# A change to a kernel

A Trainium2 kernel in raw Bass. Each change is traced through the code before it is run; then its result is given, and at the end why.

## The inputs

From the reference program:

~~~python
kernel_name = 'mk_cond_seq_d4_seqx_r8_7e983a'
~~~

The reference program's inputs, by name, type and shape:

~~~text
x: float32 [32, 32, 128]
itok_B_0_15: int32 [32]
itok_B_34_63: int32 [32]
fside_Bx16xSxS_0: float32 [32, 16, 32, 32]
itok_B_0_7: int32 [32]
condB_gatescore: float32 [32]
mask_Bx1xSxS_bk0: bool [32, 1, 32, 32]
L0_cond_down_W: float32 [32, 128]
L0_cond_down_b: float32 [32]
L0_cond_up_W: float32 [128, 32]
L0_cond_up_b: float32 [128]
L0_cond_expert_W: float32 [16, 32, 32]
L0_cond_expert_b: float32 [16, 32]
L0_cond_domain_emb: float32 [16, 32]
L0_cond_ln_gamma: float32 [128]
L0_cond_ln_beta: float32 [128]
L1_cond_W_ada: float32 [128, 256]
L1_cond_b_ada: float32 [256]
L1_cond_Wq: float32 [128, 128]
L1_cond_bq: float32 [128]
L1_cond_Wk: float32 [128, 128]
L1_cond_bk: float32 [128]
L1_cond_Wv: float32 [128, 128]
L1_cond_bv: float32 [128]
L1_cond_Wo: float32 [128, 128]
L1_cond_bo: float32 [128]
L1_cond_W1: float32 [128, 512]
L1_cond_b1: float32 [512]
L1_cond_W2: float32 [512, 128]
L1_cond_b2: float32 [128]
L1_cond_g2: float32 [128]
L1_cond_beta2: float32 [128]
L2_cond_Wi: float32 [8, 128, 512]
L2_cond_bi: float32 [8, 512]
L2_cond_Wo: float32 [8, 512, 128]
L2_cond_bo: float32 [8, 128]
L2_cond_gamma: float32 [8, 128]
L2_cond_beta: float32 [8, 128]
L3_cond_Wq: float32 [128, 128]
L3_cond_bq: float32 [128]
L3_cond_Wk: float32 [128, 128]
L3_cond_bk: float32 [128]
L3_cond_Wv: float32 [128, 128]
L3_cond_bv: float32 [128]
L3_cond_Wo: float32 [128, 128]
L3_cond_bo: float32 [128]
L3_cond_W1: float32 [128, 512]
L3_cond_b1: float32 [512]
L3_cond_W2: float32 [512, 128]
L3_cond_b2: float32 [128]
L3_cond_gamma1: float32 [128]
L3_cond_beta1: float32 [128]
L3_cond_gamma2: float32 [128]
L3_cond_beta2: float32 [128]
~~~

## The kernel

This version passes the check below. Parts that the changes do not touch are left out, as marked.

~~~python
import math
from contextlib import ExitStack
import concourse.bass as bass
from concourse import mybir
F32 = mybir.dt.float32
I32 = mybir.dt.int32
U8 = mybir.dt.uint8
BF16 = mybir.dt.bfloat16
ALU = mybir.AluOpType
ACT = mybir.ActivationFunctionType
AX = mybir.AxisListType
P = 128
B, S, D = 32, 32, 128
NB = P // S
NT = B // NB
J = 2
NU = NT // J
NS = J * NB
TOK = J * P
H, DH = 16, 8
HG = 4
H4 = H // HG
A = 32
E0, E2 = 16, 8
FF = 512
C = FF // P
VW = H4 * DH + H4
SLOTS = 2
W_SLOTS = 6
EPS = 1e-5
EPS2 = 1e-12
NEG = -1e30
TWO_PI = 2 * math.pi
PI_A = 6.28125
PI_B = 0.00193500518798828125
PI_C = TWO_PI - PI_A - PI_B
ROUND = 1.5 * 2.0**23
WARM_UP = 36
COLS = [
# ... lines 40 to 44 left out
COL = {}
# ... lines 46 to 49 left out
NCOL = _at
(C_DOWN_B, C_FREQ, C_PHASE, C_IOTA, C_BV1, C_G2, C_BETA2, C_BV3, C_G31, C_B31, C_G32, C_B32) = range(12)
C_B1_1, C_B1_3 = 12, 16
ROWS = ["g0", "be0", "bqkv1", "bk1", "bv1", "bo1", "b21", "bqkv3", "bk3", "bv3", "bo3", "b23"]
ROW = {n: i * D for i, n in enumerate(ROWS)}
BIAS = {n: i * D for i, n in enumerate(["bq1", "bk1", "bo1", "b21", "bq3", "bk3", "bo3", "b23"])}
N_ROW = len(BIAS) * D
BIAS.update({"bi": N_ROW, "bo2": N_ROW + FF, "gb2": N_ROW + FF + D})
N_BIAS = N_ROW + FF + 3 * D
SPLIT = 3 * 32
CH = 64
AT_EOUT = E2 * FF // CH
AT_ROW = AT_EOUT + E2 * 3 * D // CH
STEPS = """
w_oh0  dve  1600 -    ;
w_ang  dve  2015 -    ;
w_oh2  dve  1150 -    ;
w_ohx  dve  1700 -    ; w_oh2
w_hm   pool 200  -    ;
w_pre  pool 700  -    ;
w_neg  pool 500  -    ;
w_tb   dve  1700 -    ;
w_bc   sp   1500/100 - ; w_tb
w_be   sp   3000/100 - ; w_tb
w_t3   sp   500/3000 - ;
w_silu act  2000 silu ; w_ang
w_sel  pe   2100 -    ; w_oh0
w_selc dve  1300 -    ; w_sel
w_emb  pe   860  -    ; w_silu w_selc
w_embc dve  550  -    ; w_emb
ada    act  900/600 -    ; w_embc@0
fs     sp   500/2000 -    ;
wla    sp   5600/6000 -    ; w_oh2@0
wlb    sp   5600/6000 -    ;
down   pe   450  -    ;
gelu0  act  400  gelu ; down
expert pe   700  -    ; gelu0 w_selc@0
ebias  dve  410  -    ; expert
up     pe   450  -    ; ebias
res0   dve  410  -    ; up
stat_a dve  930  -    ; res0
rstd_a act  560  ln   ; stat_a
norm_a pool 920  -    ; rstd_a
aff_a  pool 1320 -    ; norm_a
stat_b dve  930  -    ; aff_a
rstd_b act  560  ln   ; stat_b
norm_b pool 920  -    ; rstd_b
aff_b  pool 1320 -    ; norm_b ada
tr_b   pe   220  -    ; aff_b
ev_b   act  410  -    ; tr_b
k1     pe   560  -    ; ev_b w_bc@0 w_ohx@0
qv1    pe   1500 -    ; ev_b w_bc@0 w_ohx@0
kex1   dve  1220 -    ; k1 w_hm@0
evqv1  act  620  -    ; qv1
vbd1   pool 1850 -    ; evqv1
sc1    pe   1500 -    ; evqv1 kex1 w_neg@0
sb1    dve  1210 -    ; sc1 fs
mx1    dve  1210 -    ; sb1
sub1   pool 1850 -    ; mx1
exp1   act  1060 ln   ; sub1
pt1    pe   870  -    ; exp1
evpt1  act  1060 -    ; pt1
ctx1   pe   1000 -    ; evpt1 vbd1 w_pre@0
cn1    dve  800  -    ; ctx1
ct1    pe   220  -    ; cn1
evct1  act  500  -    ; ct1
wo1    pe   560  -    ; evct1
res1   dve  410  -    ; wo1
stat_c dve  930  -    ; res1
rstd_c act  560  ln   ; stat_c
norm_c pool 920  -    ; rstd_c
tr_c   pe   220  -    ; norm_c
ev_c   act  590  -    ; tr_c
ff1    pe   1710 -    ; ev_c
act1   act  2000 gas  ; ff1
fo1    pe   1850 -    ; act1
res2   dve  410  -    ; fo1
tr_d   pe   220  -    ; res2
ev_d   act  410  -    ; tr_d
e1     pe   2200 -    ; ev_d wla wlb w_be@0
gelu2  act  1060 gelu ; e1
et     pe   870  -    ; gelu2
evet   dve  1210 -    ; et
e2     pe   1900 -    ; evet
res3   dve  410  -    ; e2
stat_e dve  930  -    ; res3
gb     pe   250  -    ; res3
rstd_e act  560  ln   ; stat_e
norm_e pool 920  -    ; rstd_e
aff_e  dve  820  -    ; norm_e gb
stat_f dve  930  -    ; aff_e
rstd_f act  560  ln   ; stat_f
norm_f pool 920  -    ; rstd_f
tr_f   pe   220  -    ; norm_f
ev_f   act  590  -    ; tr_f
k3     pe   560  -    ; ev_f
qv3    pe   1500 -    ; ev_f
kex3   dve  1220 -    ; k3
evqv3  act  620  -    ; qv3
vbd3   pool 1850 -    ; evqv3
sc3    pe   1500 -    ; evqv3 kex3
mx3    dve  1210 -    ; sc3
sub3   dve  1210 -    ; mx3
exp3   act  1060 ln   ; sub3
pt3    pe   870  -    ; exp3
evpt3  act  1060 -    ; pt3
ctx3   pe   1000 -    ; evpt3 vbd3
cn3    dve  800  -    ; ctx3
ct3    pe   220  -    ; cn3
evct3  act  500  -    ; ct3
wo3    pe   560  -    ; evct3
res4   dve  410  -    ; wo3
stat_g dve  930  -    ; res4
dx     pool 660  -    ; res4
rstd_g act  560  ln   ; stat_g
norm_g pool 920  -    ; rstd_g
tr_g   pe   220  -    ; norm_g
ev_g   act  590  -    ; tr_g
ff3    pe   1710 -    ; ev_g
act3   act  2000 gelu ; ff3
fo3    pe   1850 -    ; act3
qx     pool 1600 -    ; dx
# ... lines 172 to 174 left out
STEP = {}
# ... lines 176 to 179 left out
    STEP[_name] = (_engine, _ns[0], _ns[-1] if len(_ns) > 1 else 0, _table, _deps.split())
DRAIN = {"down": "gelu0", "expert": "ebias", "up": "res0", "tr_b": "ev_b", "k1": "kex1", "qv1": "evqv1",
         "sc1": "sb1", "pt1": "evpt1", "ctx1": "cn1", "ct1": "evct1", "wo1": "res1", "tr_c": "ev_c", "ff1": "act1",
         "fo1": "res2", "tr_d": "ev_d", "e1": "gelu2", "et": "evet", "e2": "res3", "gb": "aff_e", "tr_f": "ev_f",
         "k3": "kex3", "qv3": "evqv3", "sc3": "sub3", "pt3": "evpt3", "ctx3": "cn3", "ct3": "evct3", "wo3": "res4",
         "tr_g": "ev_g", "ff3": "act3", "fo3": "fin"}
PAIRS = {"sc1", "sc3", "pt1", "pt3", "ff1", "ff3", "e1", "et"}
SLOT_USES = {
# ... lines 188 to 193 left out
    "sc": [("sb1", ["pt1"]), ("sub3", ["pt3"])],
# ... lines 195 to 197 left out
TRANSFERS = {"ada": J, "fs": 1}
RINGS = {"fm": 2, "qv": 2}
BANKS = 8
ONCE = [n for n in STEP if n.startswith("w_")]
BANK_SEL, BANK_ONCE = (5, 6), 7
ONCE_BANKS = {5: "w_selc", 6: "w_selc", 7: "w_embc"}
ONCE_SLOTS = {("sc", 0): ("w_embc", 0), ("kex", 0): ("expert", NU - 1), ("hg", 0): ("aff_b", NU // 2 - 1),
              ("hg", 1): ("aff_b", NU - 1)}
BEHIND = {"wlb": ("wla", 0), "wla": ("wlb", 1)}
LOADED_NS = {"w_oh0": 3200, "w_ang": 3400, "w_oh2": 4500, "w_hm": 3500, "w_pre": 3500, "w_neg": 9000, "w_sel": 5200,
             "down": 5000, "res0": 7000, "aff_a": 8000, "w_emb": 9000, "w_tb": 7000, "w_t3": 20000, "wla": 6000,
             "k1": 11000, "expert": 6000}
PRESETS = 4
SIGNAL = 260
DMA_NS = 2000
TABLE_NS = 1300
TABLE_BIAS = 2500
GROUP_NS = 3000
START_NS = 8000
def slot(buf, u):
    if buf in ("wexp_a", "wexp_b"):
        return "wexp", (u * J + (buf == "wexp_b")) % W_SLOTS
    return buf, u % RINGS.get(buf, SLOTS)
def plan():
    succ = {n: [] for n in STEP}
    for n, (_, _, _, _, deps) in STEP.items():
# ... lines 224 to 226 left out
    tail = {}
    for n in reversed(list(STEP)):
        _, ns, land, _, _ = STEP[n]
        tail[n] = ns + land + SIGNAL + max([tail[m] for m in succ[n]], default=0)
# ... lines 231 to 234 left out
    rank = {(n, t): tail[n] - GROUP_NS * t for n in STEP for t in range(NU)}
    end = {}
    owner = {b: ([reader], 0) for b, reader in ONCE_BANKS.items()}
    owner.update({s: ([reader], t) for s, (reader, t) in ONCE_SLOTS.items()})
    bank_of, previous, started, issued, order = {}, {}, {}, {}, []
    left = {e: [(n, t) for n in STEP for t in range(1 if n in ONCE else NU) if STEP[n][0] == e] for e in
            ("pe", "dve", "act", "pool", "sp")}
    free = {e: 0 for e in left}
# ... lines 243 to 245 left out
    def freed(what):
        if what not in owner:
            return 0
        readers, t = owner[what]
        times = [end.get((r, t)) for r in readers]
        return None if None in times else max(times)
    def open_bank(n, at):
        found = []
        if n in PAIRS:
            for i in range(0, BANKS, 2):
                x, y = freed(i), freed(i + 1)
                if x is not None and y is not None:
                    found.append((max(x, y, at), 0, max(x, y), i))
        else:
            for i in range(BANKS):
                x, y = freed(i), freed(i ^ 1)
                if x is not None:
                    found.append((max(x, at), y is not None and y <= at, x, i))
        return min(found, default=None)
    while any(left.values()):
        choice = None
        for e, steps in left.items():
            able, seen = [], set()
            for n, t in steps:
# ... lines 270 to 284 left out
                at = max([free[e], LOADED_NS.get(n, 0)] + [x + SIGNAL for x in inputs + freed_at])
                bank = None
                if n in DRAIN:
                    taken = open_bank(n, at - SIGNAL)
# ... lines 289 to 291 left out
                    at = max(at, taken[2] + SIGNAL)
# ... lines 293 to 300 left out
        e, (at, n, t, bank, switch) = choice
        _, ns, land, tab, _ = STEP[n]
# ... lines 303 to 306 left out
        free[e] = at + ns + TABLE_NS * switch
        end[n, t] = issued[n, t] = free[e]
# ... lines 309 to 314 left out
        before = []
# ... lines 316 to 325 left out
WINDOW = {"act": 500, "dve": 200, "pe": 50}
ORDER, BANK_OF, PREVIOUS, PLANNED, ENDS = plan()
def build(nc, a, out):
    ctx = ExitStack()
    with ctx:
        def sb(name, shape, dt=F32):
            return ctx.enter_context(nc.sbuf_tensor(name, shape, dt))
        def sem(name):
            return ctx.enter_context(nc.semaphore(name))
        ps = ctx.enter_context(nc.psum_tensor("ps", [P, BANKS, 512], F32))
        tab = sb("tab", [P, NCOL])
# ... lines 337 to 343 left out
        mask_neg = sb("mask_neg", [P, NT, S], BF16)
        causal_neg = sb("causal_neg", [P, S], BF16)
        ident_bf = sb("ident_bf", [P, P], BF16)
# ... lines 347 to 352 left out
        def col(name, lo=0, n=None):
            at, w = COL[name]
            return tab[:, at + lo:at + lo + (w if n is None else n)]
        def cvec(i, parts=P):
            at = COL["cvec"][0] + i
            return tab[0:parts, at:at + 1]
        def bias_rows(name, n=D):
            return bias[:, BIAS[name]:BIAS[name] + n]
        def chosen(lo, n):
            return ohx[:].rearrange("r b s -> r (b s)")[:, lo:lo + n]
        ident = col("ident")
# ... lines 364 to 368 left out
        emb = sb("emb", [B, 2 * D])
# ... lines 370 to 373 left out
        x_in = sb("x_in", [P, NT, D])
        res = sb("res", [P, NT, D])
        resb = sb("resb", [P, NT, D])
        nrm = sb("nrm", [P, NT, D])
# ... lines 378 to 381 left out
        mv = sb("mv", [P, NT, 2])
        lnv = sb("lnv", [P, NT])
        rstd = sb("rstd", [P, NT])
        mx = sb("mx", [P, NU, HG * J * H4])
        rsum = sb("rsum", [P, NU, J * H])
        fm = sb("fm", [P, RINGS["fm"], J, HG, P])
        qv = sb("qv", [P, RINGS["qv"], 2, TOK])
        kex = sb("kex", [P, SLOTS, NS, H4, S])
        vbd = sb("vbd", [P, SLOTS, NS * HG, VW])
        sc = sb("sc", [P, SLOTS, HG, J, P])
        pt = sb("pt", [P, SLOTS, HG, J, P])
        hg = sb("hg", [P, SLOTS, C, J, P])
        wexp = sb("wexp", [P, W_SLOTS, NB, 2 * FF])
# ... lines 395 to 398 left out
        adav = hg[:].rearrange("p k c j q -> p (k c j q)").rearrange("p (t n) -> p t n", n=2 * D)
        cx = nrm
        cxt = xt
        done = {name: sem("done_" + name) for name in STEP if STEP[name][0] != "sp" and name not in TRANSFERS}
        loaded = {n: sem("loaded_" + n) for n in
                  ("xt0", "xt1", "x0", "x1", "small", "ident", "tab_ada", "tab1", "tab3", "rows", "experts0", "idx0",
                   "idx1", "idx2", "up33", "ada_b", "bias", "bias_c", "bias_e", "gate", "mask")}
        landed = {n: [sem(f"landed_{n}_{k}") for k in range(slots)] for n, slots in (("ada", NU), ("fs", RINGS["fm"]))}
# ... lines 407 to 413 left out
        half_done = sem("half_done")
        stored = sem("stored")
        def arrived(eng, name, u):
            if name in ("wla", "wlb"):
                for b in range(NB):
                    eng.wait_ge(wl_landed[b], 16 * (u * J + (name == "wlb") + 1))
                return
            k = u % len(landed[name])
            eng.wait_ge(landed[name][k], 16 * TRANSFERS[name] * (u // len(landed[name]) + 1))
        def one(name, u):
            return ps[:, BANK_OF[name, u], :]
        def two(name, u):
            at = BANK_OF[name, u]
            return ps[:, at:at + 2, :].rearrange("p b n -> p (b n)")
        def reuse(eng, name, u):
            for reader, ru in PREVIOUS[name, u]:
                eng.wait_ge(done[reader], ru + 1)
        block = ctx.enter_context(nc.Block())
        @block.sync
        def _(sp):
# ... lines 434 to 456 left out
            for name, engine, u in ORDER:
# ... lines 458 to 461 left out
                if name == "w_t3":
                    sp.dma_start(tab[:, t3:NCOL], a["tab"][:, t3:NCOL]).then_inc(loaded["tab3"], 16)
                elif name == "fs":
                    k = u % RINGS["fm"]
                    sp.dma_start(fm[:, k].rearrange("p j g q -> p j (g q)"),
                                 a["fside"][u * J:(u + 1) * J].rearrange("t p n -> p t n")
                                 ).then_inc(landed["fs"][k], 16)
                elif name in ("wla", "wlb"):
                    t = u * J + (name == "wlb")
# ... lines 471 to 504 left out
        def _(pe):
# ... lines 506 to 508 left out
            halves = [0]
            def transpose(dst, src):
                return pe.transpose(dst, src, ident)
            for name, engine, u in ORDER:
# ... lines 513 to 592 left out
                elif name in ("sc1", "sc3"):
                    pe.wait_ge(done["evqv" + layer], u + 1)
                    pe.wait_ge(done["kex" + layer], u + 1)
                    if u == 0:
                        pe.wait_ge(done["w_neg"], 1)
                    for half in range(2):
                        for g in (half, half + 2):
                            if layer == "1":
                                masked = mask_neg[:, u * J:(u + 1) * J, None, :].broadcast_to([P, J, H4, S])
                            else:
                                masked = causal_neg[:, None, None, :].broadcast_to([P, J, H4, S])
                            pe.matmul(o[:, g * TOK:(g + 1) * TOK].rearrange("p (j h s) -> p j h s", j=J, h=H4),
                                      ident_bf[:], masked, start=True, stop=False)
                        if half:
                            mm.then_inc(half_done, 1)
                            halves[0] += 1
                            pe.wait_ge(half_done, halves[0])
                        for j in range(J):
                            for b in range(NB):
                                for g in (half, half + 2):
                                    i = j * NB + b
                                    mm = pe.matmul(
                                        o[b * S:(b + 1) * S, g * TOK + j * P:g * TOK + (j + 1) * P],
                                        qv[g * S:(g + 1) * S, u % RINGS["qv"], 0, i * S:(i + 1) * S],
                                        kex[g * S:(g + 1) * S, k, i].rearrange("p h s -> p (h s)"),
                                        start=False, stop=(j == J - 1), tile_position=(g * S, b * S))
# ... lines 619 to 690 left out
                elif name == "gb":
                    for j in range(J):
                        mm = pe.matmul(o[:, j * 2 * D:(j + 1) * 2 * D], chosen(u * TOK + j * P, P),
                                       bias_rows("gb2", 2 * D), start=True, stop=True)
                mm.then_inc(done[name], 1)
        @block.scalar
        def _(act):
            chain = [0]
            def link(ins):
                chain[0] += 1
                ins.then_inc(achain, 1)
                act.wait_ge(achain, chain[0])
            def spread(name, parts, n):
                return bass.AP(a[name].tensor, 0, [[0, parts], [1, n]])
# ... lines 705 to 712 left out
            for name, engine, u in ORDER:
# ... lines 714 to 720 left out
                if name == "w_silu":
                    act.wait_ge(done["w_ang"], 1)
                    link(act.activation(silu_t[:], ang[:, 0, :], ACT.Sin))
                    ins = act.activation(silu_t[:], silu_t[:], ACT.Silu)
                    table[0] = "silu"
                elif name == "ada":
                    if u == 0:
                        act.wait_ge(done["w_embc"], 1)
                    for t in range(u * J, (u + 1) * J):
                        act.dma_start(adav[:, t, :], emb[t * NB:(t + 1) * NB, None, :].broadcast_to([NB, S, 2 * D])
                                      ).then_inc(landed["ada"][u], 16)
                    continue
                elif name == "gelu0":
                    act.wait_ge(done["down"], u + 1)
                    table[0] = "gelu"
                    ins = act.activation(hid[:, tl, :].rearrange("p j s -> p (j s)"), one("down", u)[0:A, 0:TOK],
# ... lines 737 to 787 left out
        def _(dve):
            chain = [0]
            def link(ins):
                chain[0] += 1
                ins.then_inc(dchain, 1)
                dve.wait_ge(dchain, chain[0])
# ... lines 794 to 798 left out
            for name, engine, u in ORDER:
# ... lines 800 to 891 left out
                elif name == "aff_e":
                    dve.wait_ge(done["norm_e"], u + 1)
                    dve.wait_ge(done["gb"], u + 1)
                    gb = one("gb", u).rearrange("p (j w d) -> p j w d", j=J, w=2)
                    link(dve.tensor_tensor(nrm[:, tl, :], gb[:, :, 0, :], nrm[:, tl, :], ALU.mult))
                    ins = dve.tensor_tensor(x_in[:, tl, :], gb[:, :, 1, :], nrm[:, tl, :], ALU.add)
# ... lines 898 to 906 left out
                elif name == "sb1":
                    dve.wait_ge(done["sc1"], u + 1)
                    arrived(dve, "fs", u)
                    ins = dve.tensor_tensor(sc[:, k], two("sc1", u).rearrange("p (g j q) -> p g j q", g=HG, j=J),
                                            fm[:, u % RINGS["fm"]].rearrange("p j g q -> p g j q"), ALU.add)
                elif name in ("mx1", "mx3"):
                    dve.wait_ge(done["sb1" if layer == "1" else "sc3"], u + 1)
                    scores = sc[:, k].rearrange("p g j q -> p (g j q)") if layer == "1" else two("sc3", u)
                    ins = dve.tensor_reduce(mx[:, u, :], scores.rearrange("p (n s) -> p n s", s=S), AX.X, ALU.max)
                elif name == "sub3":
                    dve.wait_ge(done["mx3"], u + 1)
                    ins = dve.tensor_tensor(sc[:, k].rearrange("p g j (h s) -> p (g j h) s", h=H4),
                                            two("sc3", u).rearrange("p (n s) -> p n s", s=S),
                                            mx[:, u, :, None].broadcast_to([P, HG * J * H4, S]), ALU.subtract)
# ... lines 921 to 931 left out
                    ins = dve.tensor_copy(hg[:, k].rearrange("p c j q -> p (c j q)"), two("et", u))
# ... lines 933 to 936 left out
                        ins = dve.scalar_tensor_tensor(nrm[:, t, :], one("fo3", u)[:, j * D:(j + 1) * D],
                                                       gate[:, t:t + 1], resb[:, t, :], ALU.mult, ALU.add)
                ins.then_inc(done[name], 1)
        @block.gpsimd
        def _(pool):
            chain = [0]
            def link(ins):
                chain[0] += 1
                ins.then_inc(pchain, 1)
                pool.wait_ge(pchain, chain[0])
            pool.memset(idle_bf[:], 0.0).then_inc(idle_ready, 1)
            pool.memset(bias[:], 0.0).then_inc(bias_clear, 1)
            for name, engine, u in ORDER:
# ... lines 950 to 964 left out
                elif name == "w_neg":
                    pool.wait_ge(loaded["ident"], 16)
                    pool.tensor_copy(ident_bf[:], ident)
                    pool.wait_ge(loaded["tab_ada"], 16)
                    pool.tensor_copy(causal_neg[:], col("causal"))
# ... lines 970 to 972 left out
                elif name.startswith("norm"):
                    pool.wait_ge(done["rstd_" + layer], u + 1)
                    before = x_in if layer == "f" else res
                    for t in tiles:
                        ins = pool.tensor_scalar(nrm[:, t, :], before[:, t, :], mv[:, t, 0:1], rstd[:, t:t + 1],
                                                 ALU.subtract, ALU.mult)
                elif name == "aff_a":
                    pool.wait_ge(done["norm_a"], u + 1)
                    if u == 0:
                        pool.wait_ge(loaded["rows"], 16)
# ... lines 983 to 986 left out
                elif name == "aff_b":
                    pool.wait_ge(done["norm_b"], u + 1)
                    arrived(pool, "ada", u)
                    link(pool.tensor_tensor(nrm[:, tl, :], nrm[:, tl, :], adav[:, tl, 0:D], ALU.mult))
                    ins = pool.tensor_tensor(res[:, tl, :], nrm[:, tl, :], adav[:, tl, D:2 * D], ALU.add)
# ... lines 992 to 999 left out
                elif name == "sub1":
                    pool.wait_ge(done["mx1"], u + 1)
# ... lines 1002 to 1016 left out
def kernel(**inputs):
# ... lines 1018 to 1023 left out
    def cols(a):
        return np.ascontiguousarray(a.reshape(-1, P).T)
    def chunks(w):
        return w.reshape(C, P, -1).transpose(1, 0, 2).reshape(P, -1)
# ... lines 1028 to 1030 left out
    half = D // 2
# ... lines 1032 to 1053 left out
    tab = np.concatenate([parts[n] for n, _ in COLS], 1)
# ... lines 1055 to 1079 left out
    for name, x in laid.items():
        x = np.ascontiguousarray(x)
        arrays[f"in_{name}"] = x
        aps[name] = nc.dram_tensor(f"in_{name}", x.shape, _mybir.dt.from_np(x.dtype), kind="ExternalInput").ap()
    out = nc.dram_tensor("out_0", (NT, P, D), _mybir.dt.float32, kind="ExternalOutput").ap()
    aps["vdram"] = nc.dram_tensor("vdram", (SLOTS, P, D), _mybir.dt.float32, kind="Internal").ap()
# ... lines 1086 to 1089 left out
~~~

## The check

Each version is built for the chip and then run in the instruction-level simulator with its race detector on. The run must end, and the outputs must be finite and agree with the reference within bounds. A version can fail by a data race, a semaphore race, a deadlock, NaN or inf, wrong values, a read of memory that it has not written, or a refusal by the build. The simulator fills memory that was never written with NaN and refuses most reads of bytes that still belong to an earlier tile. The race detector takes semaphore waits and drains, with what follows from them, as order. Queue order serves between TensorE's matmuls and transposes, except in the row-tile case below; on another engine it does not order a compute instruction's write after an earlier compute instruction's read, whatever the distance. It also counts as data races, when nothing orders them, two engines on one PSUM bank and 32-partition quadrant, reads included; two matmuls from different row tiles of one tiling mode into one bank and quadrant; and two Pool instructions in which different Q7 cores both read or both write the same 16 partitions, the cores being counted from each operand's start partition. A wait on an engine's compute instruction covers its earlier compute instructions. Most reads of SBUF or PSUM bytes last written under another tensor's name are refused, padding included.

## Change 1, to the kernel above

~~~diff
--- before.py
+++ after.py
@@ -61,114 +61,117 @@
 AT_EOUT = E2 * FF // CH
 AT_ROW = AT_EOUT + E2 * 3 * D // CH
 STEPS = """
-w_oh0  dve  1600 -    ;
-w_ang  dve  2015 -    ;
-w_oh2  dve  1150 -    ;
-w_ohx  dve  1700 -    ; w_oh2
+w_oh0  dve  1900 -    ;
+w_ang  dve  2100 -    ;
+w_oh2  dve  1050 -    ;
+w_ohx  dve  2800 -    ; w_oh2
 w_hm   pool 200  -    ;
-w_pre  pool 700  -    ;
-w_neg  pool 500  -    ;
-w_tb   dve  1700 -    ;
-w_bc   sp   1500/100 - ; w_tb
-w_be   sp   3000/100 - ; w_tb
+w_pre  pool 600  -    ;
+w_neg  pool 900  -    ;
+w_seq  pool 1900 -    ;
+w_tb   dve  1400 -    ;
+w_bc   sp   2500/100 - ; w_tb
+w_be   sp   4000/100 - ; w_tb
 w_t3   sp   500/3000 - ;
 w_silu act  2000 silu ; w_ang
-w_sel  pe   2100 -    ; w_oh0
-w_selc dve  1300 -    ; w_sel
+w_sel  pe   2300 -    ; w_oh0
+w_selc dve  1450 -    ; w_sel
 w_emb  pe   860  -    ; w_silu w_selc
-w_embc dve  550  -    ; w_emb
-ada    act  900/600 -    ; w_embc@0
-fs     sp   500/2000 -    ;
-wla    sp   5600/6000 -    ; w_oh2@0
-wlb    sp   5600/6000 -    ;
-down   pe   450  -    ;
-gelu0  act  400  gelu ; down
-expert pe   700  -    ; gelu0 w_selc@0
+w_embc dve  800  -    ; w_emb
+fs     sp   500/1600 -    ;
+fmm    pool 1900 -    ; fs w_neg@0
+wla    sp   5600/5800 -    ; w_oh2@0
+wlb    sp   5600/5800 -    ;
+down   pe   500  -    ;
+gelu0  act  460  gelu ; down
+expert pe   900  -    ; gelu0 w_selc@0
 ebias  dve  410  -    ; expert
 up     pe   450  -    ; ebias
-res0   dve  410  -    ; up
-stat_a dve  930  -    ; res0
-rstd_a act  560  ln   ; stat_a
-norm_a pool 920  -    ; rstd_a
-aff_a  pool 1320 -    ; norm_a
-stat_b dve  930  -    ; aff_a
-rstd_b act  560  ln   ; stat_b
-norm_b pool 920  -    ; rstd_b
-aff_b  pool 1320 -    ; norm_b ada
-tr_b   pe   220  -    ; aff_b
-ev_b   act  410  -    ; tr_b
-k1     pe   560  -    ; ev_b w_bc@0 w_ohx@0
-qv1    pe   1500 -    ; ev_b w_bc@0 w_ohx@0
-kex1   dve  1220 -    ; k1 w_hm@0
-evqv1  act  620  -    ; qv1
-vbd1   pool 1850 -    ; evqv1
-sc1    pe   1500 -    ; evqv1 kex1 w_neg@0
-sb1    dve  1210 -    ; sc1 fs
-mx1    dve  1210 -    ; sb1
-sub1   pool 1850 -    ; mx1
-exp1   act  1060 ln   ; sub1
-pt1    pe   870  -    ; exp1
-evpt1  act  1060 -    ; pt1
-ctx1   pe   1000 -    ; evpt1 vbd1 w_pre@0
+res0   dve  420  -    ; up
+stat_a dve  780  -    ; res0
+rstd_a act  530  ln   ; stat_a
+norm_a dve  800  -    ; rstd_a
+aff_a  pool 1450 -    ; norm_a
+ada    pe   900  -    ; w_embc@0 w_seq@0 aff_a
+stat_b dve  780  -    ; aff_a
+rstd_b act  530  ln   ; stat_b
+norm_b dve  800  -    ; rstd_b
+aff_b  dve  860  -    ; norm_b ada
+tr_b   pe   250  -    ; aff_b
+ev_b   act  370  -    ; tr_b
+k1     pe   600  -    ; ev_b w_bc@0 w_ohx@0
+qv1    pe   1650 -    ; ev_b w_bc@0 w_ohx@0
+kex1   dve  1230 -    ; k1 w_hm@0
+evqv1  act  600  -    ; qv1
+vbd1   pool 1890 -    ; evqv1
+sc1    pe   2100 -    ; evqv1 kex1
+sb1    dve  1230 -    ; sc1 fmm
+mx1    dve  1230 -    ; sb1
+sub1   pool 1910 -    ; mx1
+exp1   act  1030 ln   ; sub1
+pt1    pe   960  -    ; exp1
+evpt1  act  1030 -    ; pt1
+ctx1   pe   1200 -    ; evpt1 vbd1 w_pre@0
 cn1    dve  800  -    ; ctx1
-ct1    pe   220  -    ; cn1
-evct1  act  500  -    ; ct1
-wo1    pe   560  -    ; evct1
-res1   dve  410  -    ; wo1
-stat_c dve  930  -    ; res1
-rstd_c act  560  ln   ; stat_c
-norm_c pool 920  -    ; rstd_c
-tr_c   pe   220  -    ; norm_c
-ev_c   act  590  -    ; tr_c
-ff1    pe   1710 -    ; ev_c
-act1   act  2000 gas  ; ff1
-fo1    pe   1850 -    ; act1
-res2   dve  410  -    ; fo1
-tr_d   pe   220  -    ; res2
-ev_d   act  410  -    ; tr_d
-e1     pe   2200 -    ; ev_d wla wlb w_be@0
-gelu2  act  1060 gelu ; e1
-et     pe   870  -    ; gelu2
-evet   dve  1210 -    ; et
-e2     pe   1900 -    ; evet
-res3   dve  410  -    ; e2
-stat_e dve  930  -    ; res3
-gb     pe   250  -    ; res3
-rstd_e act  560  ln   ; stat_e
-norm_e pool 920  -    ; rstd_e
-aff_e  dve  820  -    ; norm_e gb
-stat_f dve  930  -    ; aff_e
-rstd_f act  560  ln   ; stat_f
-norm_f pool 920  -    ; rstd_f
-tr_f   pe   220  -    ; norm_f
-ev_f   act  590  -    ; tr_f
-k3     pe   560  -    ; ev_f
-qv3    pe   1500 -    ; ev_f
-kex3   dve  1220 -    ; k3
-evqv3  act  620  -    ; qv3
-vbd3   pool 1850 -    ; evqv3
-sc3    pe   1500 -    ; evqv3 kex3
-mx3    dve  1210 -    ; sc3
-sub3   dve  1210 -    ; mx3
-exp3   act  1060 ln   ; sub3
-pt3    pe   870  -    ; exp3
-evpt3  act  1060 -    ; pt3
-ctx3   pe   1000 -    ; evpt3 vbd3
+ct1    pe   250  -    ; cn1
+evct1  act  480  -    ; ct1
+wo1    pe   650  -    ; evct1
+res1   dve  420  -    ; wo1
+stat_c dve  780  -    ; res1
+rstd_c act  530  ln   ; stat_c
+norm_c dve  800  -    ; rstd_c
+tr_c   pe   250  -    ; norm_c
+ev_c   act  570  -    ; tr_c
+ff1    pe   1750 -    ; ev_c
+act1   act  1900 gas  ; ff1
+fo1    pe   2100 -    ; act1
+res2   dve  420  -    ; fo1
+tr_d   pe   250  -    ; res2
+ev_d   act  370  -    ; tr_d
+e1     pe   2500 -    ; ev_d wla wlb w_be@0
+gelu2  act  1030 gelu ; e1
+et     pe   960  -    ; gelu2
+evet   dve  1230 -    ; et
+e2     pe   2300 -    ; evet
+res3   dve  420  -    ; e2
+stat_e dve  780  -    ; res3
+gb     pe   300  -    ; res3
+rstd_e act  530  ln   ; stat_e
+norm_e dve  800  -    ; rstd_e
+aff_e  dve  860  -    ; norm_e gb
+stat_f dve  780  -    ; aff_e
+rstd_f act  530  ln   ; stat_f
+norm_f dve  800  -    ; rstd_f
+tr_f   pe   250  -    ; norm_f
+ev_f   act  570  -    ; tr_f
+k3     pe   600  -    ; ev_f
+qv3    pe   1650 -    ; ev_f
+kex3   dve  1230 -    ; k3
+evqv3  act  600  -    ; qv3
+vbd3   pool 1890 -    ; evqv3
+sc3    pe   2100 -    ; evqv3 kex3
+sb3    dve  1230 -    ; sc3
+mx3    dve  1230 -    ; sb3
+sub3   pool 1910 -    ; mx3
+exp3   act  1030 ln   ; sub3
+pt3    pe   960  -    ; exp3
+evpt3  act  1030 -    ; pt3
+ctx3   pe   1200 -    ; evpt3 vbd3
 cn3    dve  800  -    ; ctx3
-ct3    pe   220  -    ; cn3
-evct3  act  500  -    ; ct3
-wo3    pe   560  -    ; evct3
-res4   dve  410  -    ; wo3
-stat_g dve  930  -    ; res4
-dx     pool 660  -    ; res4
-rstd_g act  560  ln   ; stat_g
-norm_g pool 920  -    ; rstd_g
-tr_g   pe   220  -    ; norm_g
-ev_g   act  590  -    ; tr_g
-ff3    pe   1710 -    ; ev_g
-act3   act  2000 gelu ; ff3
-fo3    pe   1850 -    ; act3
-qx     pool 1600 -    ; dx
+ct3    pe   250  -    ; cn3
+evct3  act  480  -    ; ct3
+wo3    pe   650  -    ; evct3
+res4   dve  420  -    ; wo3
+stat_g dve  780  -    ; res4
+rstd_g act  530  ln   ; stat_g
+norm_g dve  800  -    ; rstd_g
+tr_g   pe   250  -    ; norm_g
+ev_g   act  570  -    ; tr_g
+ff3    pe   1750 -    ; ev_g
+act3   act  1900 gelu ; ff3
+fo3    pe   2100 -    ; act3
+dx     pool 720  -    ; res4
+qx     pool 1950 -    ; dx
 fin    dve  600  -    ; fo3 qx
 store  sp   100/300  -    ; fin
 """
@@ -180,8 +183,8 @@
     STEP[_name] = (_engine, _ns[0], _ns[-1] if len(_ns) > 1 else 0, _table, _deps.split())
 DRAIN = {"down": "gelu0", "expert": "ebias", "up": "res0", "tr_b": "ev_b", "k1": "kex1", "qv1": "evqv1",
          "sc1": "sb1", "pt1": "evpt1", "ctx1": "cn1", "ct1": "evct1", "wo1": "res1", "tr_c": "ev_c", "ff1": "act1",
-         "fo1": "res2", "tr_d": "ev_d", "e1": "gelu2", "et": "evet", "e2": "res3", "gb": "aff_e", "tr_f": "ev_f",
-         "k3": "kex3", "qv3": "evqv3", "sc3": "sub3", "pt3": "evpt3", "ctx3": "cn3", "ct3": "evct3", "wo3": "res4",
+         "fo1": "res2", "tr_d": "ev_d", "e1": "gelu2", "et": "evet", "e2": "res3", "gb": "aff_e", "ada": "aff_b", "tr_f": "ev_f",
+         "k3": "kex3", "qv3": "evqv3", "sc3": "sb3", "pt3": "evpt3", "ctx3": "cn3", "ct3": "evct3", "wo3": "res4",
          "tr_g": "ev_g", "ff3": "act3", "fo3": "fin"}
 PAIRS = {"sc1", "sc3", "pt1", "pt3", "ff1", "ff3", "e1", "et"}
 SLOT_USES = {
@@ -191,29 +194,30 @@
     "kex": [("kex1", ["sc1"]), ("kex3", ["sc3"])],
     "qv": [("evqv1", ["sc1", "vbd1"]), ("evqv3", ["sc3", "vbd3"])],
     "vbd": [("vbd1", ["ctx1"]), ("vbd3", ["ctx3"])],
-    "sc": [("sb1", ["pt1"]), ("sub3", ["pt3"])],
+    "sc": [("sb1", ["pt1"]), ("sb3", ["pt3"])],
     "pt": [("evpt1", ["ctx1"]), ("gelu2", ["et"]), ("evpt3", ["ctx3"])],
     "hg": [("act1", ["fo1"]), ("evet", ["e2"]), ("act3", ["fo3"])],
 }
-TRANSFERS = {"ada": J, "fs": 1}
-RINGS = {"fm": 2, "qv": 2}
+TRANSFERS = {"fs": 1}
+RINGS = {"fm": 4, "qv": 2}
 BANKS = 8
 ONCE = [n for n in STEP if n.startswith("w_")]
 BANK_SEL, BANK_ONCE = (5, 6), 7
 ONCE_BANKS = {5: "w_selc", 6: "w_selc", 7: "w_embc"}
-ONCE_SLOTS = {("sc", 0): ("w_embc", 0), ("kex", 0): ("expert", NU - 1), ("hg", 0): ("aff_b", NU // 2 - 1),
-              ("hg", 1): ("aff_b", NU - 1)}
+ONCE_SLOTS = {("sc", 0): ("w_embc", 0), ("kex", 0): ("expert", NU - 1), ("pt", 1): ("ada", NU - 1),
+              ("hg", 0): ("sb1", 2), ("hg", 1): ("sb1", 3)}
 BEHIND = {"wlb": ("wla", 0), "wla": ("wlb", 1)}
-LOADED_NS = {"w_oh0": 3200, "w_ang": 3400, "w_oh2": 4500, "w_hm": 3500, "w_pre": 3500, "w_neg": 9000, "w_sel": 5200,
-             "down": 5000, "res0": 7000, "aff_a": 8000, "w_emb": 9000, "w_tb": 7000, "w_t3": 20000, "wla": 6000,
-             "k1": 11000, "expert": 6000}
+LOADED_NS = {"w_oh0": 2700, "w_ang": 2700, "w_oh2": 2900, "w_hm": 2600, "w_pre": 2600, "w_neg": 9000, "w_seq": 9000, "w_sel": 6300,
+             "down": 6000, "res0": 6500, ("down", 2): 10000, "aff_a": 8000, "w_emb": 9000, "w_tb": 8600, "w_t3": 20000,
+             "wla": 12000, "k1": 14000}
 PRESETS = 4
-SIGNAL = 260
+SIGNAL = {"pe": 370, "dve": 70, "act": 100, "pool": 60, "sp": 0}
 DMA_NS = 2000
 TABLE_NS = 1300
 TABLE_BIAS = 2500
 GROUP_NS = 3000
 START_NS = 8000
+SHIFT = {}
 def slot(buf, u):
     if buf in ("wexp_a", "wexp_b"):
         return "wexp", (u * J + (buf == "wexp_b")) % W_SLOTS
@@ -227,12 +231,12 @@
     tail = {}
     for n in reversed(list(STEP)):
         _, ns, land, _, _ = STEP[n]
-        tail[n] = ns + land + SIGNAL + max([tail[m] for m in succ[n]], default=0)
+        tail[n] = ns + land + SIGNAL[STEP[n][0]] + max([tail[m] for m in succ[n]], default=0)
     starts = {}
     for buf, uses in SLOT_USES.items():
         for writer, readers in uses:
             starts.setdefault(writer, []).append((buf, readers))
-    rank = {(n, t): tail[n] - GROUP_NS * t for n in STEP for t in range(NU)}
+    rank = {(n, t): tail[n] - GROUP_NS * t + SHIFT.get((n, t), 0) for n in STEP for t in range(NU)}
     end = {}
     owner = {b: ([reader], 0) for b, reader in ONCE_BANKS.items()}
     owner.update({s: ([reader], t) for s, (reader, t) in ONCE_SLOTS.items()})
@@ -282,14 +286,14 @@
                     inputs.append(issued.get((BEHIND[n][0], t - BEHIND[n][1])))
                 if None in inputs or None in freed_at:
                     continue
-                at = max([free[e], LOADED_NS.get(n, 0)] + [x + SIGNAL for x in inputs + freed_at])
+                at = max([free[e], LOADED_NS.get((n, t), LOADED_NS.get(n, 0) if t == 0 else 0)] + inputs + freed_at)
                 bank = None
                 if n in DRAIN:
-                    taken = open_bank(n, at - SIGNAL)
+                    taken = open_bank(n, at)
                     if taken is None:
                         continue
                     bank = taken[3]
-                    at = max(at, taken[2] + SIGNAL)
+                    at = max(at, taken[2])
                 able.append((at, n, t, bank, e == "act" and tab not in ("-", table)))
             if not able:
                 continue
@@ -305,7 +309,8 @@
         if e == "act" and tab != "-":
             table = tab
         free[e] = at + ns + TABLE_NS * switch
-        end[n, t] = issued[n, t] = free[e]
+        issued[n, t] = free[e]
+        end[n, t] = free[e] + SIGNAL[e]
         if land:
             if e == "sp":
                 dma_free = max(dma_free, free[e])
@@ -341,9 +346,7 @@
         idx2 = sb("idx2", [SPLIT, B], I32)
         gate = sb("gate", [P, NT])
         mask_u8 = sb("mask_u8", [P, NT * S], U8)
-        mask_neg = sb("mask_neg", [P, NT, S], BF16)
-        causal_neg = sb("causal_neg", [P, S], BF16)
-        ident_bf = sb("ident_bf", [P, P], BF16)
+        mask_neg = sb("mask_neg", [P, NT, S])
         idle_bf = sb("idle_bf", [P, P], BF16)
         bias = sb("bias", [SPLIT, N_BIAS], BF16)
         raw = sb("raw", [P, 3, CH])
@@ -384,26 +387,28 @@
         rstd = sb("rstd", [P, NT])
         mx = sb("mx", [P, NU, HG * J * H4])
         rsum = sb("rsum", [P, NU, J * H])
-        fm = sb("fm", [P, RINGS["fm"], J, HG, P])
+        fm01 = sb("fm", [P, 2, J, HG, P])
         qv = sb("qv", [P, RINGS["qv"], 2, TOK])
         kex = sb("kex", [P, SLOTS, NS, H4, S])
         vbd = sb("vbd", [P, SLOTS, NS * HG, VW])
         sc = sb("sc", [P, SLOTS, HG, J, P])
         pt = sb("pt", [P, SLOTS, HG, J, P])
         hg = sb("hg", [P, SLOTS, C, J, P])
+        fm = [fm01[:, 0], fm01[:, 1], hg[:, 0].rearrange("p c j q -> p (c j q)").rearrange("p (j g q) -> p j g q", j=J, g=HG),
+              hg[:, 1].rearrange("p c j q -> p (c j q)").rearrange("p (j g q) -> p j g q", j=J, g=HG)]
         wexp = sb("wexp", [P, W_SLOTS, NB, 2 * FF])
         early = sc[:].rearrange("p k g j q -> p (k g j q)")
         experts0 = early[0:E0 + 1, 0:A * A + 2 * A]
         ada_b = early[0:B, A * A + 2 * A:A * A + 2 * A + 2 * D]
         wsel = kex[0:A, 0].rearrange("p i h s -> p (i h s)").rearrange("a (o b) -> a o b", b=B)
-        adav = hg[:].rearrange("p k c j q -> p (k c j q)").rearrange("p (t n) -> p t n", n=2 * D)
+        of_seq = pt[0:B, 1].rearrange("p g j q -> p (g j q)")
         cx = nrm
         cxt = xt
-        done = {name: sem("done_" + name) for name in STEP if STEP[name][0] != "sp" and name not in TRANSFERS}
+        done = {name: sem("done_" + name) for name in STEP if STEP[name][0] != "sp" and name != "fs"}
         loaded = {n: sem("loaded_" + n) for n in
                   ("xt0", "xt1", "x0", "x1", "small", "ident", "tab_ada", "tab1", "tab3", "rows", "experts0", "idx0",
                    "idx1", "idx2", "up33", "ada_b", "bias", "bias_c", "bias_e", "gate", "mask")}
-        landed = {n: [sem(f"landed_{n}_{k}") for k in range(slots)] for n, slots in (("ada", NU), ("fs", RINGS["fm"]))}
+        landed = {n: [sem(f"landed_{n}_{k}") for k in range(slots)] for n, slots in (("fs", RINGS["fm"]),)}
         wl_landed = [sem(f"wl_landed_{b}") for b in range(NB)]
         idle_ready = sem("idle_ready")
         preset = sem("preset")
@@ -463,7 +468,7 @@
                     sp.dma_start(tab[:, t3:NCOL], a["tab"][:, t3:NCOL]).then_inc(loaded["tab3"], 16)
                 elif name == "fs":
                     k = u % RINGS["fm"]
-                    sp.dma_start(fm[:, k].rearrange("p j g q -> p j (g q)"),
+                    sp.dma_start(fm[u].rearrange("p j g q -> p j (g q)"),
                                  a["fside"][u * J:(u + 1) * J].rearrange("t p n -> p t n")
                                  ).then_inc(landed["fs"][k], 16)
                 elif name in ("wla", "wlb"):
@@ -506,7 +511,7 @@
             pe.wait_ge(idle_ready, 1)
             for _ in range(WARM_UP):
                 pe.matmul(ps[:, BANK_ONCE, 0:P], idle_bf[:], idle_bf[:], start=True, stop=True)
-            halves = [0]
+            scored = [0]
             def transpose(dst, src):
                 return pe.transpose(dst, src, ident)
             for name, engine, u in ORDER:
@@ -593,29 +598,19 @@
                 elif name in ("sc1", "sc3"):
                     pe.wait_ge(done["evqv" + layer], u + 1)
                     pe.wait_ge(done["kex" + layer], u + 1)
-                    if u == 0:
-                        pe.wait_ge(done["w_neg"], 1)
-                    for half in range(2):
-                        for g in (half, half + 2):
-                            if layer == "1":
-                                masked = mask_neg[:, u * J:(u + 1) * J, None, :].broadcast_to([P, J, H4, S])
-                            else:
-                                masked = causal_neg[:, None, None, :].broadcast_to([P, J, H4, S])
-                            pe.matmul(o[:, g * TOK:(g + 1) * TOK].rearrange("p (j h s) -> p j h s", j=J, h=H4),
-                                      ident_bf[:], masked, start=True, stop=False)
-                        if half:
-                            mm.then_inc(half_done, 1)
-                            halves[0] += 1
-                            pe.wait_ge(half_done, halves[0])
+                    for n, g in enumerate((0, 2, 1, 3)):
+                        if n >= 2:
+                            scored[0] += 1
+                            pe.wait_ge(half_done, scored[0])
                         for j in range(J):
                             for b in range(NB):
-                                for g in (half, half + 2):
-                                    i = j * NB + b
-                                    mm = pe.matmul(
-                                        o[b * S:(b + 1) * S, g * TOK + j * P:g * TOK + (j + 1) * P],
-                                        qv[g * S:(g + 1) * S, u % RINGS["qv"], 0, i * S:(i + 1) * S],
-                                        kex[g * S:(g + 1) * S, k, i].rearrange("p h s -> p (h s)"),
-                                        start=False, stop=(j == J - 1), tile_position=(g * S, b * S))
+                                i = j * NB + b
+                                mm = pe.matmul(o[b * S:(b + 1) * S, g * TOK + j * P:g * TOK + (j + 1) * P],
+                                               qv[g * S:(g + 1) * S, u % RINGS["qv"], 0, i * S:(i + 1) * S],
+                                               kex[g * S:(g + 1) * S, k, i].rearrange("p h s -> p (h s)"),
+                                               start=True, stop=True, tile_position=(g * S, b * S))
+                        if n < 2:
+                            mm.then_inc(half_done, 1)
                 elif name in ("pt1", "pt3"):
                     pe.wait_ge(done["exp" + layer], u + 1)
                     for g in range(HG):
@@ -688,6 +683,13 @@
                                                hg[:, k, c, j, b * S:(b + 1) * S],
                                                wexp[:, t % W_SLOTS, b, FF + c * D:FF + (c + 1) * D],
                                                start=False, stop=(c == C - 1), tile_position=(0, b * S))
+                elif name == "ada":
+                    if u == 0:
+                        pe.wait_ge(done["w_embc"], 1)
+                        pe.wait_ge(done["w_seq"], 1)
+                    for j, t in enumerate(tiles):
+                        mm = pe.matmul(o[:, j * 2 * D:(j + 1) * 2 * D], of_seq[:, t * P:(t + 1) * P], emb[:],
+                                       start=True, stop=True)
                 elif name == "gb":
                     for j in range(J):
                         mm = pe.matmul(o[:, j * 2 * D:(j + 1) * 2 * D], chosen(u * TOK + j * P, P),
@@ -723,13 +725,6 @@
                     link(act.activation(silu_t[:], ang[:, 0, :], ACT.Sin))
                     ins = act.activation(silu_t[:], silu_t[:], ACT.Silu)
                     table[0] = "silu"
-                elif name == "ada":
-                    if u == 0:
-                        act.wait_ge(done["w_embc"], 1)
-                    for t in range(u * J, (u + 1) * J):
-                        act.dma_start(adav[:, t, :], emb[t * NB:(t + 1) * NB, None, :].broadcast_to([NB, S, 2 * D])
-                                      ).then_inc(landed["ada"][u], 16)
-                    continue
                 elif name == "gelu0":
                     act.wait_ge(done["down"], u + 1)
                     table[0] = "gelu"
@@ -889,12 +884,20 @@
                     link(ins)
                     for t in tiles:
                         ins = dve.bn_aggr(mv[:, t, :], bn[:, t, :])
-                elif name == "aff_e":
-                    dve.wait_ge(done["norm_e"], u + 1)
-                    dve.wait_ge(done["gb"], u + 1)
-                    gb = one("gb", u).rearrange("p (j w d) -> p j w d", j=J, w=2)
+                elif name.startswith("norm"):
+                    dve.wait_ge(done["rstd_" + layer], u + 1)
+                    before = x_in if layer == "f" else res
+                    for t in tiles:
+                        ins = dve.tensor_scalar(nrm[:, t, :], before[:, t, :], mv[:, t, 0:1], rstd[:, t:t + 1],
+                                                 ALU.subtract, ALU.mult)
+                elif name in ("aff_b", "aff_e"):
+                    rows_of = "ada" if name == "aff_b" else "gb"
+                    dve.wait_ge(done["norm_" + layer], u + 1)
+                    dve.wait_ge(done[rows_of], u + 1)
+                    gb = one(rows_of, u).rearrange("p (j w d) -> p j w d", j=J, w=2)
+                    after = res if name == "aff_b" else x_in
                     link(dve.tensor_tensor(nrm[:, tl, :], gb[:, :, 0, :], nrm[:, tl, :], ALU.mult))
-                    ins = dve.tensor_tensor(x_in[:, tl, :], gb[:, :, 1, :], nrm[:, tl, :], ALU.add)
+                    ins = dve.tensor_tensor(after[:, tl, :], gb[:, :, 1, :], nrm[:, tl, :], ALU.add)
                 elif name in ("kex1", "kex3"):
                     dve.wait_ge(done["k" + layer], u + 1)
                     if name == "kex1" and u == 0:
@@ -906,18 +909,20 @@
                         hm8[:, None, :, None].broadcast_to([P, NS, H4, S]), ALU.mult)
                 elif name == "sb1":
                     dve.wait_ge(done["sc1"], u + 1)
-                    arrived(dve, "fs", u)
+                    dve.wait_ge(done["fmm"], u + 1)
                     ins = dve.tensor_tensor(sc[:, k], two("sc1", u).rearrange("p (g j q) -> p g j q", g=HG, j=J),
-                                            fm[:, u % RINGS["fm"]].rearrange("p j g q -> p g j q"), ALU.add)
-                elif name in ("mx1", "mx3"):
-                    dve.wait_ge(done["sb1" if layer == "1" else "sc3"], u + 1)
-                    scores = sc[:, k].rearrange("p g j q -> p (g j q)") if layer == "1" else two("sc3", u)
-                    ins = dve.tensor_reduce(mx[:, u, :], scores.rearrange("p (n s) -> p n s", s=S), AX.X, ALU.max)
-                elif name == "sub3":
-                    dve.wait_ge(done["mx3"], u + 1)
+                                            fm[u].rearrange("p j g q -> p g j q"), ALU.add)
+                elif name == "sb3":
+                    dve.wait_ge(done["sc3"], u + 1)
+                    if u == 0:
+                        dve.wait_ge(loaded["tab_ada"], 16)
                     ins = dve.tensor_tensor(sc[:, k].rearrange("p g j (h s) -> p (g j h) s", h=H4),
                                             two("sc3", u).rearrange("p (n s) -> p n s", s=S),
-                                            mx[:, u, :, None].broadcast_to([P, HG * J * H4, S]), ALU.subtract)
+                                            col("causal")[:, None, :].broadcast_to([P, HG * J * H4, S]), ALU.add)
+                elif name in ("mx1", "mx3"):
+                    dve.wait_ge(done["sb" + layer], u + 1)
+                    ins = dve.tensor_reduce(mx[:, u, :], sc[:, k].rearrange("p g j (h s) -> p (g j h) s", h=H4), AX.X,
+                                            ALU.max)
                 elif name in ("cn1", "cn3"):
                     dve.wait_ge(done["ctx" + layer], u + 1)
                     p8 = one("ctx" + layer, u)[:, 0:J * HG * VW].rearrange("p (n w) -> p n w", n=J * HG)
@@ -963,19 +968,13 @@
                         vbd[:].rearrange("p k n w -> p (k n) w")[:, :, H4 * DH:VW],
                         col("seq_mask")[:, None, :].broadcast_to([P, SLOTS * NS * HG, H4]))
                 elif name == "w_neg":
-                    pool.wait_ge(loaded["ident"], 16)
-                    pool.tensor_copy(ident_bf[:], ident)
-                    pool.wait_ge(loaded["tab_ada"], 16)
-                    pool.tensor_copy(causal_neg[:], col("causal"))
                     pool.wait_ge(loaded["mask"], 16)
                     ins = pool.tensor_scalar(mask_neg[:].rearrange("p t k -> p (t k)"), mask_u8[:], NEG, None,
                                              ALU.mult)
-                elif name.startswith("norm"):
-                    pool.wait_ge(done["rstd_" + layer], u + 1)
-                    before = x_in if layer == "f" else res
-                    for t in tiles:
-                        ins = pool.tensor_scalar(nrm[:, t, :], before[:, t, :], mv[:, t, 0:1], rstd[:, t:t + 1],
-                                                 ALU.subtract, ALU.mult)
+                elif name == "w_seq":
+                    pool.wait_ge(loaded["ident"], 16)
+                    ins = pool.tensor_copy(of_seq.rearrange("b (c s) -> b c s", s=S),
+                                           tab[0:B, 0:B, None].broadcast_to([B, B, S]))
                 elif name == "aff_a":
                     pool.wait_ge(done["norm_a"], u + 1)
                     if u == 0:
@@ -984,11 +983,14 @@
                     offset = rows[:, None, D:2 * D].broadcast_to([P, J, D])
                     link(pool.tensor_tensor(nrm[:, tl, :], nrm[:, tl, :], gain, ALU.mult))
                     ins = pool.tensor_tensor(res[:, tl, :], nrm[:, tl, :], offset, ALU.add)
-                elif name == "aff_b":
-                    pool.wait_ge(done["norm_b"], u + 1)
-                    arrived(pool, "ada", u)
-                    link(pool.tensor_tensor(nrm[:, tl, :], nrm[:, tl, :], adav[:, tl, 0:D], ALU.mult))
-                    ins = pool.tensor_tensor(res[:, tl, :], nrm[:, tl, :], adav[:, tl, D:2 * D], ALU.add)
+                elif name == "fmm":
+                    arrived(pool, "fs", u)
+                    if u == 0:
+                        pool.wait_ge(done["w_neg"], 1)
+                    slot_fm = fm[u].rearrange("p j g (h s) -> p j (g h) s", h=H4)
+                    for j, t in enumerate(tiles):
+                        ins = pool.tensor_tensor(slot_fm[:, j], slot_fm[:, j],
+                                                 mask_neg[:, t, None, :].broadcast_to([P, H, S]), ALU.add)
                 elif name in ("vbd1", "vbd3"):
                     pool.wait_ge(done["evqv" + layer], u + 1)
                     n = NS * HG
@@ -997,8 +999,8 @@
                         qv[:, u % RINGS["qv"], 1, :].rearrange("p (n d) -> p n d", d=DH)[:, :, None, :].broadcast_to(
                             [P, n, H4, DH]),
                         col("seq_mask")[:, None, :, None].broadcast_to([P, n, H4, DH]), ALU.mult)
-                elif name == "sub1":
-                    pool.wait_ge(done["mx1"], u + 1)
+                elif name in ("sub1", "sub3"):
+                    pool.wait_ge(done["mx" + layer], u + 1)
                     every = sc[:, k].rearrange("p g j (h s) -> p (g j h) s", h=H4)
                     ins = pool.tensor_tensor(every, every, mx[:, u, :, None].broadcast_to([P, HG * J * H4, S]),
                                              ALU.subtract)
~~~

### Trace

1. Hunks in order.
 - STEPS: new `w_seq`, `fmm`, `sb3`. `ada` moves act to pe, `norm_*` and `aff_b` pool to dve, `sub3` dve to pool. Costs change.
 - DRAIN adds `"ada": "aff_b"`, and `sc3` drains at `sb3`. SLOT_USES `sc` is written by `sb3`. RINGS `fm` is 4. ONCE_SLOTS gains `("pt", 1)` and changes `hg`.
 - Planner: `SIGNAL` becomes per engine, `LOADED_NS` may be keyed by (n, t), and `SHIFT` is empty.
 - Buffers: `mask_neg` becomes F32; `causal_neg` and `ident_bf` go; `fm` becomes a list over `fm01` and `hg`; `of_seq` lies in `pt` slot 1; `adav` goes.
 - Semaphores: `done` gains the new steps, and `landed` keeps only `fs`, with 4.
 - PE: `sc1`/`sc3` lose the mask matmuls and use `half_done` differently; `ada` is a matmul.
 - DVE: norm, aff_b, sb3, mx. Pool: w_neg, w_seq, fmm, sub1/sub3.

2. Planner. Does the step order stay topological for `reversed(list(STEP))`? `ada` follows `aff_a`, `fmm` follows `fs`, and `sb3` lies between `sc3` and `mx3`: yes. `SIGNAL[STEP[n][0]]` has a key for all five engines. `end` now includes the signal, so the removed `+ SIGNAL` terms match. Parts of `plan` are left out, the building of PREVIOUS among them; the printed `freed`, `owner` and `reuse` show its intent.

3. Score matmuls. NU = 4, TOK = 256, so g = 0, 1 fill the first bank of the pair and g = 2, 3 the second. Row tile is `g * S`. Does g = 1 meet g = 0 in one bank and quadrant? Order is 0, 2, 1, 3. Trip u = 0: the last matmul of g = 0 raises `half_done` to 1 and that of g = 2 to 2; before g = 1, `scored` = 1 is awaited, before g = 3, 2. A later step, the second overall, raises to 3 and 4 and awaits 3 and 4; the last of eight steps awaits 15 and 16.

4. Can the wait for 1 be met by g = 2's increment instead? The Trainium skill's TensorE page states that matmuls start and complete in program order, so the first increment is g = 0's and it covers all eight of its matmuls. Every increment is by one engine; there is no semaphore race here. After g = 1 no wait is needed against g = 3, in the other bank.

5. PSUM bits. Every score matmul is now `start=True, stop=True` on its own 32 x 128 block. Clearing bits over a bank and quadrant does not clear data, and nothing accumulates in those blocks. Row 4 of eight in a group (j = 0, b = 3) writes partitions 96-127 only; the blocks together cover all 1024 columns on 128 partitions. No unwritten read by `sb1` or `sb3`.

6. The layer-1 mask. `w_neg` writes `mask_neg` as fp32, 0 or -1e30. `fmm` adds it to `fm[u]`: `slot_fm[:, j]` is [128, 16, 32] and the mask is broadcast over H = 16. Old code spread the same [p, t, s] over h for each g. Values agree. `fmm` waits for the DMA by `arrived(pool, "fs", u)`: slot u % 4, 16 * 1 * (0 + 1) = 16, one transfer per semaphore. The mask is awaited at u = 0. The two instructions (j = 0, 1) touch disjoint columns, both from partition 0, so core k keeps its own partitions. `sb1` waits `done["fmm"]` at u + 1. Closed.

7. `fm[2]` and `fm[3]` are `hg` slots 0 and 1. Who else writes them? `act1` at u = 0 is the first; ONCE_SLOTS gives the reader `("sb1", 2)`, so `reuse` awaits `done["sb1"]` >= 3, and for slot 1 it awaits 4. `sb1` itself followed `fmm` and the DMA. The old tenant `adav` is gone, so the early DMA meets nothing. The bytes are read under the name `hg`, the writing tensor's own.

8. Can `act1` 0 waiting for `sb1` 2 form a cycle? `sb1` 2 needs `sc` slot 0, freed by `pt1` 0, and `qv`/`kex` slot 0, freed by `sc1` 0 and `vbd1` 0. None waits for `act1`. `ff1` 0 and 1 may hold two bank pairs, leaving two for `sc1` 2 and 3. The planner only places a step whose inputs, slots and banks are already placed, so the queue orders contain no cycle of these.

9. `of_seq` is `pt[0:B, 1]`, 1024 columns. `w_seq` copies `tab[0:B, 0:B, None]` over s, so column c * 32 + s holds row c of the identity, provided that the identity stands at column 0; the COLS list is left out, and the wait on `loaded["ident"]` fits that. Tile t takes columns 128t to 128t + 127, sequences 4t to 4t + 3, which matches the old `emb[t * NB:(t + 1) * NB]`. The operands are [32, 128] and [32, 256] fp32; two outputs fill 512 columns, one bank.

10. Order for `of_seq`: PE awaits `w_embc` and `w_seq` at u = 0 and keeps that for later u. `evpt1` at u = 1 overwrites slot 1, freed by `("ada", 3)`, count 4. By the table `ada` 3 needs `aff_a` 3, `w_embc` and `w_seq`, besides a bank, so no circle through `pt`. `done["ada"]` exists now and the common `mm.then_inc(done[name], 1)` raises it. Whether `tiles` is bound in the PE loop is left out; it is bound in the DVE and Pool loops.

11. `aff_b` on DVE. It waits for `norm_b` (its own engine) and for `ada`, links the product to the sum, and reads one PSUM operand per instruction. Scale is w = 0 and shift w = 1, as `adav` had 0:D and D:2D. Does `res1`, also on DVE, read `res` without a wait? `wo1` follows `tr_b`, which follows `done["aff_b"]`; the order comes through semaphores.

12. Norms on DVE: does `norm_b` overwrite `nrm` under `aff_a` on Pool? `rstd_b` follows `stat_b`, which follows `aff_a`. `stat_b` rewriting `mv` after `norm_a`: `aff_a` waits `norm_a`. `stat_c` after `norm_b`: `aff_b` waits it, then the chain of step 11. `norm_f` after `aff_e`: `stat_f` depends on `aff_e` by the table; its wait line is left out but is an unchanged same-engine read. `norm_c` and `norm_g` come after `ct1`/`ct3` have read `cx`, through `wo` and `res`.

13. Layer 3. `sb3` adds `col("causal")` over 32 groups of 32, fp32, in (g j h) s order, and awaits `tab_ada` at u = 0, the same load that `causal_neg` awaited. `mx3` reads `sc` after `done["sb3"]`; `sub3` on Pool reads SBUF only, so Pool touches no PSUM. The bank is released at `sb3`, its only reader.

14. Removed waits. PE no longer awaits `w_neg`; nothing it reads is written there now. Pool no longer awaits `tab_ada` and awaits `ident` in `w_seq`; printed Pool readers of `tab` use `seq_mask`, planned in `w_pre` well before `w_neg` in the old version, hence with a wait of its own (its lines are partly left out). Space: `mask_neg` grows 512 bytes, 320 go; growth is 192 bytes per partition.

15. Weighing. No printed line gives a fault. The riskiest new access is the use of `hg` and `pt` slot 1 as early storage; `("hg", 0): ("sb1", 2)`, `("hg", 1): ("sb1", 3)` and `("pt", 1): ("ada", NU - 1)` close it, and the two-count `half_done` closes the row-tile conflict. What remains is the left-out column order of `tab` and the left-out planner lines. The forecast is a pass.

Verdict before the run: it passes the check (chance of passing: 82 in 100).

### Result

The version passed the check.

## Why change 1 passed

A near version failed with a data race:

~~~text
RaceCondition: Single-core race (core 0)
READ(mask_neg) without proper synchronization with prior op WRITE(mask_neg) which is Pool instruction #11, but this READ is only synchronized with Pool instructions through #4.
Prior Instruction I-3139 :  PL TensorScalarPtr wait:S[loaded_mask]>=16 out=[dt.float32@mask_neg_set:[[256, 128], [1, 256]]] in=[dt.uint8@mask_u8_set:[[256, 128], [1, 256]], -1000000000000000000000000000000] op0=AluOpType.mult reverse0=False op1=AluOpType.bypass reverse1=False apply_transpose=False is_tensor_scalar_addr=False is_scalar_tensor_tensor=False is_tensor_tensor_scan=False negate_second_output=False  update:S[done_w_neg]++1
[cut]
~~~

From that version to this one:

~~~diff
--- before.py
+++ after.py
@@ -218,4 +218,5 @@
 GROUP_NS = 3000
 START_NS = 8000
+SHIFT = {}
 def slot(buf, u):
     if buf in ("wexp_a", "wexp_b"):
@@ -236,5 +237,5 @@
         for writer, readers in uses:
             starts.setdefault(writer, []).append((buf, readers))
-    rank = {(n, t): tail[n] - GROUP_NS * t for n in STEP for t in range(NU)}
+    rank = {(n, t): tail[n] - GROUP_NS * t + SHIFT.get((n, t), 0) for n in STEP for t in range(NU)}
     end = {}
     owner = {b: ([reader], 0) for b, reader in ONCE_BANKS.items()}
@@ -985,4 +986,6 @@
                 elif name == "fmm":
                     arrived(pool, "fs", u)
+                    if u == 0:
+                        pool.wait_ge(done["w_neg"], 1)
                     slot_fm = fm[u].rearrange("p j g (h s) -> p j (g h) s", h=H4)
                     for j, t in enumerate(tiles):
~~~

The reader of `mask_neg` is the place where the near version broke. In the kernel before the change TensorE read it, behind `pe.wait_ge(done["w_neg"], 1)`. The change removes that wait and moves the read into `fmm` on Pool, the engine that also writes the mask in `w_neg`. The dependency `fmm pool 1900 - ; fs w_neg@0` only fixes the queue order. What orders the read is `if u == 0: pool.wait_ge(done["w_neg"], 1)`; the later trips, u = 1 to 3, come after that wait in the same queue.

The near version lacks those two lines. Its message names the write, Pool instruction #11 (I-3139, `update:S[done_w_neg]++1`), and says that the read is synchronized only through Pool #4. The reading instruction is cut off; it is likely the first `fmm` sum, the only printed reader of `mask_neg`. The empty `SHIFT` adds 0 to each rank and orders nothing.

The deciding rule comes from the message: a Pool read of bytes that an earlier Pool instruction wrote needs a wait or an explicit drain. The Trainium skill's GPSIMD page states the hazard for partitions that a different core wrote. Here write and read both start at partition 0, so the checker asks for more than that page does. Neither version was run on a chip (not run).

The trace in hindsight. The forecast was right. Step 6 decided it: it finds that `fmm` adds the mask, and says "The mask is awaited at u = 0", the very line whose absence failed the near version. Step 15 ranked the `hg` and `pt` reuse as riskier; the near run shows that the `mask_neg` read was exposed too. Step 2 (`plan`), step 9 (identity at column 0 of `tab`), step 10 (`tiles` in the PE loop) and step 14 (the waits of `w_pre`) rested on left-out lines. The pass settles these for the simulator: the plan is built, the values agree, and no race was reported on `half_done`, `hg` or `pt`.

To carry over. When a change moves the reader of a buffer onto the Pool engine that also writes it, check that an explicit wait that covers the write, or an explicit drain, stands before the first read; a dependency in the schedule table gives only queue order.
